# A change to a kernel

A Trainium2 kernel in raw Bass for eight cores. Each change is traced through the code before it is run; then its result is given, and at the end why.

## The inputs

From the reference program:

~~~python
kernel_name = 'mk_decoder_preln_d1_seqx_r4_022de9'
~~~

The reference program's inputs, by name, type and shape, before any split over the cores:

~~~text
x: float32 [4, 512, 1024]
ctx_4096: float32 [4, 64, 1024]
mask_SxS2_bk0: bool [512, 64]
L0_attn_ln_w: float32 [1024]
L0_attn_ln_b: float32 [1024]
L0_attn_Wq: float32 [1024, 1024]
L0_attn_Wk: float32 [256, 1024]
L0_attn_Wv: float32 [256, 1024]
L0_attn_Wo: float32 [1024, 1024]
L0_xattn_w_q: float32 [1024, 1024]
L0_xattn_w_k: float32 [256, 1024]
L0_xattn_w_v: float32 [256, 1024]
L0_xattn_w_out: float32 [1024, 1024]
L0_ffn_route_w: float32 [8, 1024]
L0_ffn_A: float32 [8, 16, 1024]
L0_ffn_Bw: float32 [8, 1024, 16]
~~~

## The kernel

This version passes the check below. Parts that the changes do not touch are left out, as marked.

~~~python
from contextlib import ExitStack
import concourse.bass as bass
from concourse import mybir
F32 = mybir.dt.float32
F16 = mybir.dt.float16
BF16 = mybir.dt.bfloat16
I32 = mybir.dt.int32
U8 = mybir.dt.uint8
ACT = mybir.ActivationFunctionType
ALU = mybir.AluOpType
AX = mybir.AxisListType
CORES = 8
P = 128
B, S, D = 4, 512, 1024
HALVES = CORES // B
SQ = S // HALVES
C = 64
H, G, DH = 32, 8, 32
R = H // G
E, LR = 8, 16
NT = S // P
QT = SQ // P
KC = D // P
KV = G * DH
# ... lines 25 to 32 left out
PAIRS = R // 2
HP = H // 2
PER_G = PAIRS * NT
STEPS = HP * NT
LATE = KC * D // 2
class Chain:
    def __init__(self, eng, sem):
        self.eng, self.sem, self.n = eng, sem, 0
    def link(self, ins):
        self.n += 1
        ins.then_inc(self.sem, 1)
        self.eng.wait_ge(self.sem, self.n)
# ... lines 45 to 49 left out
def rsqrt(eng, ch, out, v, tmp, iters=3):
# ... lines 51 to 67 left out
def norm_factors(dve, ch, norm, t):
    own = slice(t, t + 1)
    v, r = norm["va"][:, own], norm["rs"][:, own]
    tmp = norm["tmp"][:, own]
    ch.link(dve.tensor_scalar(v, norm["mv"][:, t, 1:2], EPS, None, ALU.add))
# ... lines 73 to 77 left out
    ch.link(dve.tensor_scalar(v, norm["mv"][:, t, 0:1], -1.0, None, ALU.mult))
    return dve.tensor_tensor(v, v, r, ALU.mult)
def normalise(act, z, norm, xt, t):
    return act.activation(z[:, t, :], xt[:, t, :], ACT.Identity, scale=norm["rs"][:, t:t + 1], bias=norm["va"][:, t:t + 1])
def ring_wait(eng, sem, use, ring):
    if use >= ring:
# ... lines 84 to 94 stand in the diff
    ch.link(dve.tensor_scalar(mean, total, 1.0 / size, None, ALU.mult))
    ch.link(dve.tensor_scalar(steps, pos, mean, None, ALU.mult))
    ch.link(dve.tensor_scalar(steps.bitcast(I32), steps.bitcast(I32), EXPONENT, None, ALU.bitwise_and))
    return dve.tensor_scalar(steps, steps, 1.5, None, ALU.mult)
def round_row(eng, row, step):
    return eng.tensor_scalar(row, row, step, step, ALU.add, ALU.subtract)
# ... lines 101 to 103 left out
def rows_of_wo(keep):
    places = [keep["Wo"]] + keep["late"]
    rows = [p[:].bitcast(F32).rearrange("p (j n) -> p j n", n=D) for p in places]
    return [r[:, j, :] for r in rows for j in range(r.shape[1])]
def project(nc, a, keep):
    ctx = ExitStack()
    with ctx:
        def sb(name, shape, dt):
            return ctx.enter_context(nc.sbuf_tensor("p_" + name, shape, dt))
        def sem(name):
            return ctx.enter_context(nc.semaphore("p_" + name))
        xt, wm, wr, cst, headsK, headsQ, Vs, id16 = (keep[n] for n in ("xt", "wm", "wr", "cst", "headsK", "headsQ", "Vs", "id16"))
        id32, wsum_o, pos_o = keep["id32"], keep["wsum_o"], keep["pos_o"]
        nat_o = rows_of_wo(keep)
        raw_k = sb("raw_k", [P, KC, KV], F32)
        raw_v = sb("raw_v", [P, KC, KV], F32)
# ... lines 120 to 126 stand in the diff
        ones = keep["ones"]
        magic = sb("magic", [P, 1], F32)
        junk = sb("junk", [P, 2, D], BF16)
        wsum = sb("wsum", [P, 2], F32)
        wpart = sb("wpart", [P, KC // 2], F32)
# ... lines 132 to 147 stand in the diff
        sq = sb("sq", [P, NT], F32)
# ... lines 149 to 151 left out
        psA = ctx.enter_context(nc.psum_tensor("p_psA", [P, 4, S], F32))
        psT = [ctx.enter_context(nc.psum_tensor(f"p_psT{i}", [P, S], F32)) for i in range(2)]
        psX = ctx.enter_context(nc.psum_tensor("p_psX", [P, S], F32))
        psW = ctx.enter_context(nc.psum_tensor("p_psW", [P, 5], F32))
        lnw_rows = psA[:, 0:2].rearrange("p a n -> p (a n)")
        lnb_rows = psA[:, 2:4].rearrange("p a n -> p (a n)")
        psQ = [psT[0][:], psT[1][:], psX[:], psA[:, 0]]
        GUESS_K, TOTAL_V, TOTAL_K, TOTAL_Q, GUESS_O = range(5)
        x_in = [sem(f"x_in{t}") for t in range(NT)]
        ident_in, ln_in, angles_in, pos_k_in, pos_o_in = sem("ident_in"), sem("ln_in"), sem("angles_in"), sem("pos_k_in"), sem("pos_o_in")
# ... lines 162 to 168 stand in the diff
        q_full = sem("q_full")
        guessed_k, guessed_o, nat_k_round = sem("guessed_k"), sem("guessed_o"), sem("nat_k_round")
        summed_k, summed_v, summed_q = sem("summed_k"), sem("summed_v"), sem("summed_q")
        totalled, total_read = sem("totalled"), sem("total_read")
# ... lines 173 to 176 left out
        limited = [sem(f"limited{n}") for n in range(3)]
        limited_act, limited_dve = sem("limited_act"), sem("limited_dve")
        cos_k, turned_k, k_hi, k_lo = sem("cos_k"), sem("turned_k"), sem("k_hi"), sem("k_lo")
# ... lines 180 to 191 stand in the diff
        def unit_in(u):
            n, kp = divmod(u, KP)
# ... lines 194 to 199 left out
        def own_heads(i):
# ... lines 201 to 207 stand in the diff
            return own[:, :, DH:2 * DH], turn_c[:, buf, at].rearrange("p (h d) -> p h d", d=DH), own[:, :, 0:DH]
# ... lines 209 to 216 stand in the diff
            sp.dma_start(raw_v[:], a["wvT"].rearrange("p (k n) -> p k n", k=KC)).then_inc(raw_v_in, 16)
            sp.dma_start(raw_k[:], a["wkT"].rearrange("p (k n) -> p k n", k=KC)).then_inc(raw_k_in, 16)
            for k in range(KC):
                sp.dma_start(raw_q[:, k, :], a["wqT"][:, k * D:(k + 1) * D]).then_inc(raw_q_in[k], 16)
            nat = a["wo_nat"].rearrange("(p j) n -> p j n", p=P)
            for j in range(ROWS_O):
                sp.dma_start(nat_o[j], nat[:, j, :]).then_inc(nat_o_in[j], 16)
        @block.tensor
        def _(pe):
            def total(use, chunks):
                if use == TOTAL_V:
                    pe.wait_ge(total_read, 1)
                elif use >= TOTAL_K:
                    pe.wait_ge(scaled[(WV, WK, WQ)[use - TOTAL_K]], 1)
                for i, src in enumerate(chunks):
                    mm = pe.matmul(psW[:, use:use + 1], ones[:], src, start=(i == 0), stop=(i == len(chunks) - 1))
                mm.then_inc(totalled, 1)
            def transpose_act(t):
                pe.wait_ge(q_magic, t + 1)
                for n in range(2):
                    ring_wait(pe, t_free, 2 * t + n, 2)
                    for j in range(KP):
# ... lines 239 to 271 stand in the diff
                    pe.wait_ge(limited_act, LIMITED_ON_ACT.index(u) + 1)
                elif u in LIMITED_ON_DVE:
                    pe.wait_ge(limited_dve, LIMITED_ON_DVE.index(u) + 1)
                else:
# ... lines 276 to 291 stand in the diff
                for n in range(2):
                    act.wait_ge(t_full, 2 * t + n + 1)
                    act.activation(aT[:, KP * n:KP * n + KP, t * P:(t + 1) * P], psT[n][:].rearrange("p (k q) -> p k q", k=KP),
                                   ACT.Copy, bias=-MAGIC).then_inc(t_free, 1)
# ... lines 296 to 298 left out
            def limit_unit(u):
                act.wait_ge(clipped[WQ], u + 1)
                act.activation(unit_out(u), unit_in(u), ACT.Copy, bias=-MAGIC).then_inc(limited_act, 1)
            def values_high(t):
                act.wait_ge(kv_full, t + 1)
                act.activation(Vs[:, t, :, 0:DH], psA[:, t, KV:2 * KV].rearrange("p (g d) -> p g d", g=G), ACT.Copy,
                               scale=sx[:, t:t + 1]).then_inc(v_hi, 1)
# ... lines 306 to 310 left out
            def queries_high(i):
# ... lines 312 to 315 left out
                buf, at = turn_half(i)
# ... lines 317 to 321 left out
            def sum_wq(i):
                for k in (2 * i, 2 * i + 1):
                    act.wait_ge(raw_q_in[k], 16)
                if i >= 1:
                    act.wait_ge(summed_q, i)
# ... lines 327 to 338 stand in the diff
            add_pair(raw_v[:], wsum[:, 0:1]).then_inc(summed_v, 1)
# ... lines 340 to 368 stand in the diff
                pool.wait_ge(tok_scale, t // 2 + 1)
                pool.tensor_scalar(y[t], y[t], sq[:, t:t + 1], MAGIC, ALU.mult, ALU.add).then_inc(q_magic, 1)
            def divide(n, w):
                pool.wait_ge(scaled[n], 1)
                pool.tensor_scalar(w, w, wr[:, n:n + 1], MAGIC, ALU.mult, ALU.add).then_inc(rounded[n], 1)
# ... lines 374 to 379 left out
            def limit_unit(u):
                pool.wait_ge(clipped[WQ], u + 1)
                pool.tensor_scalar(unit_out(u), unit_in(u), 1.0, -MAGIC, ALU.mult, ALU.add).then_inc(limited[WQ], 1)
            def turn_keys(t):
                pool.wait_ge(cos_k, t + 1)
                own = slice(t * KV, (t + 1) * KV)
                pool.tensor_tensor(turn_c[:, 0, own], turn_c[:, 0, own], turn_s[:, 0, own], ALU.add).then_inc(turned_k, 1)
            def keys_low():
                pool.wait_ge(k_hi, 1)
                k_ = headsK.rearrange("p t g c -> p (t g) c")
                pool.tensor_tensor(k_[:, :, 2 * DH:], turn_c[:, 0].rearrange("p (h d) -> p h d", d=DH), k_[:, :, 0:DH],
                                   ALU.subtract).then_inc(k_lo, 1)
# ... lines 392 to 398 stand in the diff
                pool.tensor_tensor(lower, whole, upper, ALU.subtract)
            pool.wait_ge(raw_v_in, 16)
            divide(WV, raw_v[:])
# ... lines 402 to 406 left out
            limit(WK, raw_k[:], Wt[:, :, 0:KV])
            to_integers(2)
            to_integers(3)
# ... lines 410 to 422 stand in the diff
            for i in range(HALF_TURNS):
# ... lines 424 to 430 left out
        def _(dve):
# ... lines 432 to 435 left out
            dve.wait_ge(ident_in, 16)
            ch.link(dve.tensor_copy(id16[:], id32[:]))
            def stats(t):
                dve.wait_ge(x_in[t], 16)
                tile_stats(dve, ch, mv[:, t, :], bn[:, t, :], xt[:, t, :], held[:, 0:1])
# ... lines 441 to 447 stand in the diff
                for _ in range(3):
# ... lines 449 to 458 left out
            def largest(t):
                add_bias(t)
                ins = dve.tensor_reduce(am[:, t:t + 1], y[t], AX.X, ALU.max, apply_absolute_value=True)
                if t % 2 == 1:
                    ch.link(ins)
# ... lines 464 to 468 left out
            def scale_of(n, use, size):
                dve.wait_ge(totalled, use + 1)
                ch.link(dve.tensor_scalar(wm[:, n:n + 1], psW[:, use:use + 1], 1.0 / size, EPS, ALU.mult, ALU.max))
                dve.reciprocal(wr[:, n:n + 1], wm[:, n:n + 1]).then_inc(scaled[n], 1)
            def clip(n, w):
                return dve.tensor_scalar(w, w, MAGIC + 1, MAGIC - 1, ALU.min, ALU.max).then_inc(clipped[n], 1)
            def clip_unit(u):
# ... lines 476 to 480 left out
                if u in LIMITED_ON_DVE:
                    dve.wait_ge(clipped[WQ], u + 1)
                    dve.tensor_scalar(unit_out(u), unit_in(u), MAGIC, None, ALU.subtract).then_inc(limited_dve, 1)
# ... lines 484 to 490 stand in the diff
            def turn_keys(t):
                dve.wait_ge(v_hi, t + 1)
                turn(psA[:, t, 0:KV], KV, sx_k[:, t:t + 1], t, 0, t * KV).then_inc(cos_k, 1)
                dve.scalar_tensor_tensor(Vs[:, t, :, DH + 1:], psA[:, t, KV:2 * KV].rearrange("p (g d) -> p g d", g=G),
                                         sx[:, t:t + 1], Vs[:, t, :, 0:DH], ALU.mult, ALU.subtract).then_inc(kv_free, 1)
            stats(0)
# ... lines 497 to 505 stand in the diff
            dve.wait_ge(total_read, GUESS_K + 1)
            ch.link(dve.tensor_scalar(step_k[:], pos_k[:], guess[:], None, ALU.mult))
            ch.link(dve.tensor_scalar(step_k[:].bitcast(I32), step_k[:].bitcast(I32), EXPONENT, None, ALU.bitwise_and))
# ... lines 509 to 526 stand in the diff
            ch.link(dve.tensor_scalar(sx_k[:], sx[:], wm[:, WK:WK + 1], 1.0 / SHRINK, ALU.mult, ALU.mult))
            dve.wait_ge(angles_in, 32)
            scale_of(WQ, TOTAL_Q, D * D)
            dve.wait_ge(scaled[WQ], 1)
# ... lines 531 to 551 stand in the diff
                    lower, whole, upper = query_parts(i)
                    dve.tensor_tensor(lower, whole, upper, ALU.subtract)
EARLY = PER_G + 6
# ... lines 555 to 557 left out
def rows_at(step):
    def before(step):
        return min(FIRST + 2 * step, EARLY + step, STEPS)
# ... lines 561 to 567 stand in the diff
NE = E * LR
# ... lines 569 to 575 stand in the diff
def dve_chunks(h):
    return 2 if h % 2 == 1 and h < HP * KC // (2 * KC - 2) or h in (HP - 4, HP - 3, HP - 1) else 1
def attend(nc, a, keep, parts):
    ctx = ExitStack()
    with ctx:
        def sb(name, shape, dt):
            return ctx.enter_context(nc.sbuf_tensor("a_" + name, shape, dt))
        def pb(name, shape, dt=F32):
            return ctx.enter_context(nc.psum_tensor("a_" + name, shape, dt))
        def sem(name):
            return ctx.enter_context(nc.semaphore("a_" + name))
        xt, Wo, wr, cst, headsK, headsQ, Vs, id16 = (keep[n] for n in ("xt", "Wo", "wr", "cst", "headsK", "headsQ", "Vs", "id16"))
        kB, vB, ctx_kv = keep["kB"], keep["vB"], keep["ctx_kv"]
        whole, z, norm, mb = (keep[n] for n in ("whole", "z", "norm", "mb"))
        wm, wsum_o, nat_o, nat_o_in = keep["wm"], keep["wsum_o"], rows_of_wo(keep), keep["nat_o_in"]
        step_o = keep["step_o"]
        junk = sb("junk", [P, 2, D], BF16)
# ... lines 593 to 597 left out
        st = sb("st", [P, ST_RING, 1 + PAIRS, S], F16)
# ... lines 599 to 601 left out
        nm = sb("nm", [P, 2, NT, PAIRS], F16)
# ... lines 603 to 612 left out
        psT = pb("psT", [P, 2 * S], F16)
        psM = [pb(f"psM{i}", [P, S]) for i in range(2)]
        psS = [pb(f"psS{i}", [P, S]) for i in range(2)]
        psC = pb("psC", [P, S])
        psO = [pb(f"psO{i}", [P, S]) for i in range(2)]
        first_banks = psM + psO + psS
        wo_sum = psC[:, 2 * C + KV:2 * C + KV + 1]
        O = [bank[:, 0:NT * (DH + 1)].rearrange("p (t c) -> p t c", t=NT) for bank in psO]
        fixed = sem("fixed")
        raw_in = [sem(f"raw_in{i}") for i in range(RAW_RING)]
        scaled, clipped, split_hi = sem("scaled"), sem("clipped"), sem("split_hi")
        done = [sem(f"done{i}") for i in range(RAW_RING)]
        wo_total, nat_o_round, summed_o, wo_scaled = (sem(n) for n in ("wo_total", "nat_o_round", "summed_o", "wo_scaled"))
        ctx_in, whole_in, ctx_full = sem("ctx_in"), sem("whole_in"), sem("ctx_full")
        t_full, t_free = sem("t_full"), sem("t_free")
# ... lines 628 to 634 stand in the diff
        o_scale, o_magic, o_int = sem("o_scale"), sem("o_magic"), sem("o_int")
# ... lines 636 to 642 stand in the diff
        t_order += [("out", t) for t in range(QT)]
        assert len(t_order) == T_USES
        t_place = {use: i for i, use in enumerate(t_order)}
# ... lines 646 to 688 left out
        def _(pe):
            def t_bank(*use):
                ring_wait(pe, t_free, t_place[use], 1)
                return psT
            def stack(g, n):
                bank = t_bank("stack", g, n)
# ... lines 695 to 697 left out
                for i in range(2):
                    for t in range(QT):
                        at = (S if n == 0 else 0) + i * SQ + t * P
                        mm = pe.transpose(bank[0:96, at:at + P], headsQ[:, t, R * g + 2 * n + i, :], id16[:])
                mm.then_inc(t_full, 1)
            def rows(w):
                g, pr, t = w // PER_G, w // NT % PAIRS, w % NT
                pe.wait_ge(t_free, t_place["stack", g, pr] + 1)
                bank, ring = bank_of(w)
                ring_wait(pe, m_free, w, ring)
                pe.matmul(bank[:], st[0:96, g % ST_RING, 1 + pr, t * P:(t + 1) * P], st[0:96, g % ST_RING, 0, :],
                          start=True, stop=True).then_inc(m_full, 1)
# ... lines 710 to 732 stand in the diff
                pe.matmul(psS[step % 2][:], st[0:97, g % ST_RING, 0, c * P:(c + 1) * P], st[0:97, g % ST_RING, 1 + pr, :],
                          start=True, stop=True).then_inc(s_full, 1)
            def weigh(h, t):
# ... lines 736 to 741 left out
                bank = O[h % 2]
# ... lines 743 to 748 left out
            def project_context(step):
# ... lines 750 to 754 left out
                for i, k in (divmod(n, KC) for n in share):
                    if i < 2:
                        mm = pe.matmul(psC[:, i * C:(i + 1) * C], wk[:, k, i * P:(i + 1) * P], cf[:, k, 0, :], start=(k == 0), stop=(k == KC - 1))
                    else:
                        mm = pe.matmul(psC[:, 2 * C:2 * C + KV], cf[:, k].rearrange("p a c -> p (a c)"), wv[:, k, :],
                                       start=(k == 0), stop=(k == KC - 1))
# ... lines 761 to 772 stand in the diff
            for step in range(STEPS):
                g, i = divmod(step, PER_G)
# ... lines 775 to 781 left out
                if i == MAX_AT and g + 1 < G:
                    max_rows(g + 1)
                if i in STACK_AT and g + 3 < G:
                    stack(g + 3, STACK_AT[i])
# ... lines 786 to 792 stand in the diff
                if CTX_AT <= step < CTX_AT + CTX_STEPS:
                    project_context(step)
# ... lines 795 to 801 stand in the diff
                for k in range(KC):
                    mm = pe.transpose(bank[:, k * P:(k + 1) * P], qi[:, t, k * P:(k + 1) * P], id16[:])
                mm.then_inc(t_full, 1)
            transpose_out(0)
            for t in range(QT):
                pe.wait_ge(t_free, t_place["out", t] + 1)
                for n in range(2):
                    use = STEPS + 2 * t + n
                    ring_wait(pe, m_free, use, 2)
                    for k in range(KC):
                        mm = pe.matmul(psM[use % 2][:], oT[:, t, k, :], Wo[:, k * D + n * S:k * D + (n + 1) * S], start=(k == 0), stop=(k == KC - 1))
# ... lines 813 to 819 stand in the diff
                act.wait_ge(t_full, t_place["stack", g, n] + 1)
                first, num = ((0, 2), (2, 1))[n]
                act.activation(st[0:96, g % ST_RING, first:first + num, :].rearrange("p a q -> p (a q)"), psT[0:96, 0:num * S],
# ... lines 823 to 834 stand in the diff
                    act.wait_ge(pv_done, h - 2)
                act.wait_ge(s_full, step + 1)
                act.activation(pt[:, h % 3, c, :], psS[step % 2][:], ACT.Exp).then_inc(s_free, 1)
            def split_high(i):
                n, at, cols = pieces[i]
# ... lines 840 to 848 stand in the diff
                wait_piece(act, i)
                if i == rounds[0]:
                    act.wait_ge(wo_scaled, 1)
                act.activation(w, w, ACT.Identity, scale=wr[:, WO:WO + 1], bias=magic[:]).then_inc(scaled, 1)
# ... lines 853 to 863 stand in the diff
                if step > 0:
                    exps(step)
                if step < 2:
                    lay_stack(2, step)
                if i == MAX_AT and g + 1 < G:
# ... lines 869 to 876 stand in the diff
                    else:
                        scale_piece(i)
            act.wait_ge(o_scale, 1)
            act.activation(y[:, 1, :], att[:, 1, :], ACT.Identity, scale=osq[:, 1:2], bias=magic[:]).then_inc(o_magic, 1)
            for t in range(QT):
                act.wait_ge(t_full, t_place["out", t] + 1)
# ... lines 883 to 910 left out
        def _(dve):
# ... lines 912 to 929 left out
            def split_low(i):
                n, at, cols = pieces[i]
                dve.wait_ge(split_hi, splits.index(i) + 1)
                dve.scalar_tensor_tensor(parts[n][1][:, at:at + cols], raw[:, i % RAW_RING, 0:cols], UP, parts[n][0][:, at:at + cols],
                                         ALU.mult, ALU.subtract).then_inc(done[i % RAW_RING], 1)
            def clip_piece(i):
                w = raw[:, i % RAW_RING, :]
                dve.wait_ge(scaled, rounds.index(i) + 1)
                dve.tensor_scalar(w, w, MAGIC + 1, MAGIC - 1, ALU.min, ALU.max).then_inc(clipped, 1)
# ... lines 939 to 946 stand in the diff
                maxima(w)
            dve.wait_ge(mask_in, 16)
            dve.tensor_scalar(mb[:], mk[:], -MASKED, MASKED, ALU.mult, ALU.add)
            for step in range(STEPS):
# ... lines 951 to 954 left out
                if h >= 1 and c < dve_chunks(h - 1):
# ... lines 956 to 963 stand in the diff
                    dve.tensor_scalar(cst[:, 3:4], wm[:, WO:WO + 1], 1.0 / QB, None, ALU.mult)
# ... lines 965 to 1001 left out
            ch.link(dve.tensor_scalar(va, norm["mv"][:, :, 1], EPS, None, ALU.add))
            rsqrt(dve, ch, rs, va, norm["tmp"][:])
            ch.link(dve.tensor_scalar(va, norm["mv"][:, :, 0], -1.0, None, ALU.mult))
# ... lines 1005 to 1009 left out
NH = 2 * R
# ... lines 1011 to 1014 left out
def finish(nc, a, keep, parts, out):
    ctx = ExitStack()
    with ctx:
        def sb(name, shape, dt):
            return ctx.enter_context(nc.sbuf_tensor("b_" + name, shape, dt))
        def pb(name, shape, dt=F32):
            return ctx.enter_context(nc.psum_tensor("b_" + name, shape, dt))
        def sem(name):
            return ctx.enter_context(nc.semaphore("b_" + name))
# ... lines 1024 to 1046 left out
        xt = keep["xt"]
# ... lines 1048 to 1066 left out
        psX = [pb(f"psX{i}", [P, S]) for i in range(2)]
        psQ = [pb(f"psQ{i}", [P, S]) for i in range(2)]
        psW = [pb(f"psW{i}", [P, S]) for i in range(2)]
        psC = pb("psC", [P, NH, C])
        psV = pb("psV", [P, S])
        O = psV[:, 0:4 * 2 * (DH + 1)].rearrange("p (a h c) -> p a h c", a=4, h=2)
        fixed = sem("fixed")
# ... lines 1074 to 1115 left out
        def _(pe):
# ... lines 1117 to 1153 left out
            def scores(u):
                t, gp = divmod(u, GP)
                if t == 0:
                    pe.wait_ge(q_free, gp + 1)
                if u == 0:
                    pe.wait_ge(fixed, 1)
                    pe.wait_ge(ctx_lo, 1)
                ring_wait(pe, c_free, u, 1)
                pe.matmul(psC[:], idb[:], bc(mb[:, t, :], 1, NH), start=True, stop=False)
                for i in range(2):
                    g = 2 * gp + i
                    q = [p[:, g, t * P:(t + 1) * P] for p in qT]
                    mm = products(psC[:, R * i:R * i + R, :], three(q, [p[:, g] for p in kB]), first=False, last=(i == 1))
                mm.then_inc(c_full, 1)
# ... lines 1168 to 1202 left out
            def expert_rows(t):
                pe.wait_ge(x_free, x_place["ln3", t, 1] + 1)
                bank = q_bank(q_exp(t))
# ... lines 1206 to 1209 left out
            def transpose_wh(t):
                pe.wait_ge(wh_ready, t + 1)
                bank = x_bank("wh", t, 0)
                pe.transpose(bank[:, 0:P], wh[:, t].rearrange("p e r -> p (e r)"), idf[:]).then_inc(x_full, 1)
            def expert_out(t, n):
                pe.wait_ge(x_free, x_place["wh", t, 0] + 1)
# ... lines 1216 to 1222 stand in the diff
            for gp in range(2):
# ... lines 1224 to 1332 left out
            def stats(t):
                tile_stats(dve, ch, norm["mv"][:, t, :], norm["bn"][:, t, :], xt[:, t, :], held[:])
# ... lines 1335 to 1421 left out
def build(nc, a, out):
    ctx = ExitStack()
    with ctx:
        def sb(name, shape, dt):
            return ctx.enter_context(nc.sbuf_tensor(name, shape, dt))
# ... lines 1427 to 1429 left out
        keep = {
            "xt": sb("xt", [P, NT, D], F32),
# ... lines 1432 to 1435 left out
            "id16": sb("id16", [P, P], F16),
            "id32": sb("id32", [P, P], F32),
            "ones": sb("ones", [P, P], F32),
            "late": [sb(f"wq_late_{p}", [P, LATE], F16) for p in ("hi", "lo")],
            "wsum_o": sb("wsum_o", [P, 1 + ROWS_O], F32),
            "pos_o": sb("pos_o_rows", [P, ROWS_O], F32),
            "step_o": sb("step_o", [P, ROWS_O], F32),
            "nat_o_in": [ctx.enter_context(nc.semaphore(f"nat_o_in{j}")) for j in range(ROWS_O)],
# ... lines 1444 to 1453 left out
        parts = {n: [sb(f"{n}_{p}", [P, cols], F16)[:] for p in ("hi", "lo")] for n, cols in SPLITS}
# ... lines 1455 to 1459 left out
def kernel(x, ctx_4096, mask_SxS2_bk0, L0_attn_ln_w, L0_attn_ln_b, L0_attn_Wq, L0_attn_Wk, L0_attn_Wv, L0_attn_Wo,
# ... lines 1461 to 1473 left out
        return ((np.arange(rows, dtype=np.float32) + np.float32(0.5)) * np.float32(D // LANES)).reshape(P, rows // P)
    shared = {
# ... lines 1476 to 1478 left out
        "woT": chunked(np.asarray(L0_attn_Wo).T),
        "wk_nat": np.asarray(L0_attn_Wk),
# ... lines 1481 to 1488 stand in the diff
        "wv": chunked(np.asarray(L0_xattn_w_v).T),
        "wout": chunked(np.asarray(L0_xattn_w_out).T),
# ... lines 1491 to 1495 left out
    for core in range(CORES):
        b, half = divmod(core, HALVES)
        own = slice(half * SQ, (half + 1) * SQ)
# ... lines 1499 to 1508 left out
~~~

## The check

Each version is built for the chip and then run in the instruction-level simulator with its race detector on. The run must end, and the outputs must be finite and agree with the reference within bounds. A version can fail by a data race, a semaphore race, a deadlock, NaN or inf, wrong values, a read of memory that it has not written, or a refusal by the build. The simulator fills memory that was never written with NaN and refuses most reads of bytes that still belong to an earlier tile.

## Change 1, to the kernel above

~~~diff
--- before.py
+++ after.py
@@ -84,11 +84,12 @@
         eng.wait_ge(sem, use - ring + 1)
 def keep_warm(pe, num, bank, lhs, rhs):
     for _ in range(num):
-        pe.matmul(bank[:], lhs, rhs, start=True, stop=True)
+        pe.matmul(bank, lhs, rhs, start=True, stop=True)
 WARM_KEYS, WARM_QUERIES, WARM_OUT, WARM_NORM = 10, 8, 10, 24
 WARM_PROJECT = 24
 WARM_TURN = (5, 7)
 WARM_EXPERT = (19, 2, 2)
+SUMS_PROJECT = 2
 WQ, WK, WV, WO = range(4)
 ROWS_K, ROWS_O = KV // P, D // P
 def spacing(dve, ch, steps, pos, mean, total, size):
@@ -120,7 +121,6 @@
         raw_q = sb("raw_q", [P, KC, D], F32)
         nat_k = sb("nat_k", [P, ROWS_K, D], F32)
         Wt = sb("Wt", [P, KC, 2 * KV + D], F16)
-        lnc = sb("lnc", [P, 2, KC], F32)
         cs = sb("cs", [P, NT, DH], F32)
         sn = sb("sn", [P, NT, DH], F32)
         pos_k = sb("pos_k", [P, ROWS_K], F32)
@@ -132,16 +132,18 @@
         wguess = sb("wguess", [P, 1], F32)
         guess = sb("guess", [P, 1], F32)
         step_k = sb("step_k", [P, ROWS_K], F32)
-        y_first = sb("y", [P, 2, D], F32)
+        y_all = sb("y", [P, NT, D], F32)
         step_o = keep["step_o"]
         aT = sb("aT", [P, KC, S], F16)
-        turn_c = sb("turn_c", [P, 2, D], F32)
+        turn_c = sb("turn_c", [P, 3, D], F32)
         turn_s = sb("turn_s", [P, 2, D], F32)
-        y = [y_first[:, 0], y_first[:, 1], turn_s[:, 0], turn_s[:, 1]]
+        lnr = turn_c[0:1, 1:3, :]
+        y = [y_all[:, t] for t in range(NT)]
         bn = sb("bn", [P, NT, 12], F32)
         mv = sb("mv", [P, NT, 2], F32)
         va = sb("va", [P, NT], F32)
         held = sb("held", [P, 1], F32)
+        moments = sb("moments", [P, QT, 3], F32)
         rs = sb("rs", [P, NT], F32)
         tmp = sb("tmp", [P, NT], F32)
         am = sb("am", [P, NT], F32)
@@ -162,7 +164,8 @@
         nat_k_in, raw_k_in, raw_v_in = sem("nat_k_in"), sem("raw_k_in"), sem("raw_v_in")
         raw_q_in = [sem(f"raw_q_in{k}") for k in range(KC)]
         fixed = sem("fixed")
-        ln_full, ln_read = sem("ln_full"), sem("ln_read")
+        ln_full, lnw_read, ln_read = sem("ln_full"), sem("lnw_read"), sem("ln_read")
+        moment, act_stats = sem("moment"), sem("act_stats")
         tok_scale, q_magic = sem("tok_scale"), sem("q_magic")
         t_full, t_free = sem("t_full"), sem("t_free")
         kv_full, kv_free = sem("kv_full"), sem("kv_free")
@@ -180,12 +183,14 @@
         cos_done, turned, turned_last, hi_done = sem("cos_done"), sem("turned"), sem("turned_last"), sem("hi_done")
         v_hi = sem("v_hi")
         nat_o_in = keep["nat_o_in"]
+        nat_o_round = sem("nat_o_round")
         dve_links = sem("dve_links")
         block = ctx.enter_context(nc.Block())
         HALF_TURNS = 2 * QT
         UNITS_Q = KC
         KP = KC // 2
         SCALED_ON_POOL = (3, 5, 7)
+        KEYS_AFTER = {3: (0, 1), 5: (2, 3)}
         LIMITED_ON_ACT = (3, 6)
         LIMITED_ON_DVE = (7,)
         LIMITED_ON_POOL = tuple(u for u in range(UNITS_Q) if u not in LIMITED_ON_ACT + LIMITED_ON_DVE)
@@ -201,7 +206,7 @@
             n, t = divmod(i, QT)
             return headsQ[:, t, n * (H // 2):(n + 1) * (H // 2)]
         def turn_half(i):
-            return (1 + i // 2) % 2, slice(i % 2 * S, (i % 2 + 1) * S)
+            return 1 + i // 2, slice(i % 2 * S, (i % 2 + 1) * S)
         def query_parts(i):
             buf, at = turn_half(i)
             own = own_heads(i)
@@ -209,8 +214,6 @@
         @block.sync
         def _(sp):
             sp.dma_start(id32[:], a["ident"]).then_inc(ident_in, 16)
-            sp.dma_start(lnc[:, 0, :], a["ln_w"]).then_inc(ln_in, 16)
-            sp.dma_start(lnc[:, 1, :], a["ln_b"]).then_inc(ln_in, 16)
             for t in range(NT):
                 sp.dma_start(xt[:, t, :], a["x"][t * P:(t + 1) * P, :]).then_inc(x_in[t], 16)
             sp.dma_start(nat_k[:], a["wk_nat"].rearrange("(p j) n -> p j n", p=P)).then_inc(nat_k_in, 16)
@@ -239,33 +242,39 @@
                         k = KP * n + j
                         mm = pe.transpose(psT[n][:, j * P:(j + 1) * P], y[t][:, k * P:(k + 1) * P], id32[:])
                     mm.then_inc(t_full, 1)
-            pe.wait_ge(ident_in, 16)
             pe.wait_ge(ln_in, 32)
-            for i, rows in enumerate((lnw_rows, lnb_rows)):
-                for k in range(KC):
-                    mm = pe.transpose(rows[:, k * P:(k + 1) * P], lnc[:, i, k:k + 1].broadcast_to([P, P]), id32[:])
+            pe.wait_ge(fixed, 2)
+            for i in range(2):
+                for n in range(2):
+                    mm = pe.matmul(psA[:, 2 * i + n], ones[0:1, :], lnr[:, i, n * S:(n + 1) * S], start=True, stop=True)
                 mm.then_inc(ln_full, 1)
-            pe.wait_ge(fixed, 2)
             pe.wait_ge(guessed_k, 1)
             total(GUESS_K, [wguess[:]])
             pe.wait_ge(summed_v, 1)
             total(TOTAL_V, [wsum[:, 0:1]])
             pe.wait_ge(summed_k, 1)
             total(TOTAL_K, [wsum[:, 1:2]])
-            for t in range(NT):
+            for t in range(QT):
                 transpose_act(t)
-            keep_warm(pe, WARM_KEYS, psX, ones[:].bitcast(F16)[:, 0:P], Wt[:, 0, 0:S])
-            pe.wait_ge(ln_read, 1)
-            pe.wait_ge(limited[WK], 1)
-            pe.wait_ge(limited[WV], 1)
-            for t in range(NT):
+            keep_warm(pe, WARM_KEYS, psX[:], ones[:].bitcast(F16)[:, 0:P], Wt[:, 0, 0:S])
+            def project_kv(t):
                 pe.wait_ge(t_free, 2 * t + 2)
                 for k in range(KC):
                     mm = pe.matmul(psA[:, t], aT[:, k, t * P:(t + 1) * P], Wt[:, k, 0:2 * KV], start=(k == 0), stop=(k == KC - 1))
                 mm.then_inc(kv_full, 1)
+            pe.wait_ge(lnw_read, 1)
+            pe.wait_ge(limited[WK], 1)
+            pe.wait_ge(limited[WV], 1)
+            project_kv(0)
             pe.wait_ge(summed_q, KC // 2)
             total(TOTAL_Q, [wpart[:, i:i + 1] for i in range(KC // 2)])
-            keep_warm(pe, WARM_QUERIES, psX, Wt[:, 0, 0:P], Wt[:, 0, 0:S])
+            project_kv(1)
+            for t in range(QT, NT):
+                transpose_act(t)
+            pe.wait_ge(ln_read, 1)
+            for t in range(QT, NT):
+                project_kv(t)
+            keep_warm(pe, WARM_QUERIES, psX[:], Wt[:, 0, 0:P], Wt[:, 0, 0:S])
             for u in range(UNITS_Q):
                 n, kp = divmod(u, KP)
                 if u in LIMITED_ON_ACT:
@@ -276,16 +285,16 @@
                     pe.wait_ge(limited[WQ], LIMITED_ON_POOL.index(u) + 1)
                 if u == KP:
                     pe.wait_ge(kv_free, 1)
+                    pe.wait_ge(guessed_o, 1)
+                    total(GUESS_O, [wsum_o[:, 0:1]])
                 for k in (2 * kp, 2 * kp + 1):
                     for t in range(QT):
                         mm = pe.matmul(psQ[2 * n + t], aT[:, k, t * P:(t + 1) * P],
                                        Wt[:, k, 2 * KV + n * S:2 * KV + (n + 1) * S], start=(k == 0), stop=(k == KC - 1))
                         if k == KC - 1:
                             mm.then_inc(q_full, 1)
-            pe.wait_ge(guessed_o, 1)
-            total(GUESS_O, [wsum_o[:, 0:1]])
             pe.wait_ge(cos_done, 1)
-            keep_warm(pe, WARM_PROJECT, psT[0], Wt[:, 0, 0:P], Wt[:, 0, 0:S])
+            keep_warm(pe, WARM_PROJECT, psT[0][:], Wt[:, 0, 0:P], Wt[:, 0, 0:S])
         @block.scalar
         def _(act):
             def lay_act(t):
@@ -327,12 +336,26 @@
                 else:
                     act.wait_ge(summed_k, 1)
                 add_pair(raw_q[:, 2 * i:2 * i + 2, :], wpart[:, i:i + 1]).then_inc(summed_q, 1)
+            def moments_of(t):
+                act.wait_ge(x_in[t], 16)
+                own = moments[:, t - QT]
+                act.activation(junk[:, t % 2, :], xt[:, t, :], ACT.Copy, scale=-1.0 / D, accum_out=own[:, 0:1]).then_inc(moment, 1)
+                act.wait_ge(moment, t - QT + 1)
+                act.activation(junk[:, t % 2, :], xt[:, t, :], ACT.Square, bias=own[:, 0:1], accum_out=own[:, 1:2]).then_inc(act_stats, 1)
+            def sum_wo(j):
+                act.wait_ge(nat_o_round, j + 1)
+                act.activation(junk[:, j % 2, :], nat_o[j], ACT.Abs, accum_out=wsum_o[:, 1 + j:2 + j])
+            act.dma_start(lnr[:, 0, :], a["ln_w"].unsqueeze(0)).then_inc(ln_in, 16)
+            act.dma_start(lnr[:, 1, :], a["ln_b"].unsqueeze(0)).then_inc(ln_in, 16)
             act.dma_start(pos_k[:], a["pos_k"]).then_inc(pos_k_in, 16)
+            act.wait_ge(fixed, 2)
+            moments_of(2)
+            moments_of(3)
             act.dma_start(cs[:], a["cos"].rearrange("(t p) d -> p t d", p=P)).then_inc(angles_in, 16)
             act.dma_start(sn[:], a["sin"].rearrange("(t p) d -> p t d", p=P)).then_inc(angles_in, 16)
             act.dma_start(pos_o[:], a["pos_o"]).then_inc(pos_o_in, 16)
-            act.wait_ge(fixed, 2)
             act.wait_ge(nat_k_in, 16)
+            act.wait_ge(act_stats, QT)
             add_pair(nat_k[:], wguess[:]).then_inc(guessed_k, 1)
             act.wait_ge(raw_v_in, 16)
             act.wait_ge(guessed_k, 1)
@@ -340,29 +363,31 @@
             act.wait_ge(nat_k_round, ROWS_K)
             act.wait_ge(summed_v, 1)
             add_pair(nat_k[:], wsum[:, 1:2]).then_inc(summed_k, 1)
-            sum_wq(0)
-            lay_act(0)
-            sum_wq(1)
-            lay_act(1)
-            sum_wq(2)
-            lay_act(2)
+            for i in range(3):
+                sum_wq(i)
+            for t in range(QT):
+                lay_act(t)
             sum_wq(3)
-            lay_act(3)
             act.wait_ge(scaled[WQ], 1)
             for u in range(UNITS_Q):
                 if u not in SCALED_ON_POOL:
                     scale_unit(u)
-                if u in (1, 2, 4, 6):
-                    values_high((1, 2, 4, 6).index(u))
+                if u in (1, 2):
+                    lay_act(QT + u - 1)
+                if u == KP - 1:
+                    act.wait_ge(nat_o_in[0], 16)
+                    act.wait_ge(summed_q, KC // 2)
+                    act.activation(junk[:, 0, :], nat_o[0], ACT.Abs, accum_out=wsum_o[:, 0:1]).then_inc(guessed_o, 1)
+                if u in KEYS_AFTER:
+                    for t in KEYS_AFTER[u]:
+                        values_high(t)
                 if u - 1 in LIMITED_ON_ACT:
                     limit_unit(u - 1)
-            act.wait_ge(pos_o_in, 16)
-            act.wait_ge(nat_o_in[0], 16)
-            act.wait_ge(summed_q, KC // 2)
-            act.activation(junk[:, 0, :], nat_o[0], ACT.Abs, accum_out=wsum_o[:, 0:1]).then_inc(guessed_o, 1)
             keys_high()
             for i in range(HALF_TURNS):
                 queries_high(i)
+                if i < SUMS_PROJECT:
+                    sum_wo(i)
         @block.gpsimd
         def _(pool):
             def to_integers(t):
@@ -392,7 +417,7 @@
             def turn_queries(i):
                 pool.wait_ge(cos_done, i + 1)
                 buf, at = turn_half(i)
-                pool.tensor_tensor(turn_c[:, buf, at], turn_c[:, buf, at], turn_s[:, buf, at], ALU.add).then_inc(turned, 1)
+                pool.tensor_tensor(turn_c[:, buf, at], turn_c[:, buf, at], turn_s[:, buf % 2, at], ALU.add).then_inc(turned, 1)
             def queries_low(i):
                 pool.wait_ge(hi_done, i + 1)
                 lower, whole, upper = query_parts(i)
@@ -410,13 +435,13 @@
             pool.wait_ge(scaled[WQ], 1)
             scale_unit(3)
             limit_unit(0)
+            limit_unit(1)
             scale_unit(5)
-            limit_unit(1)
             limit_unit(2)
+            turn_keys(0)
+            turn_keys(1)
             scale_unit(7)
             limit_unit(4)
-            turn_keys(0)
-            turn_keys(1)
             limit_unit(5)
             turn_keys(2)
             turn_keys(3)
@@ -441,7 +466,7 @@
             def weigh_centred(t):
                 if t == 0:
                     dve.wait_ge(ln_full, 2)
-                dve.scalar_tensor_tensor(y[t], xt[:, t, :], mv[:, t, 0:1], lnw_rows, ALU.subtract, ALU.mult)
+                return dve.scalar_tensor_tensor(y[t], xt[:, t, :], mv[:, t, 0:1], lnw_rows, ALU.subtract, ALU.mult)
             def ln_factors():
                 ch.link(dve.tensor_scalar(va[:], mv[:, :, 1], 1.0 + EPS, EPS * EPS, ALU.mult, ALU.add))
                 ch.link(dve.tensor_scalar(rs[:].bitcast(I32), va[:].bitcast(I32), -0.5, RSQRT_SEED, ALU.mult, ALU.add))
@@ -484,7 +509,7 @@
             def turn(src, width, scale, t, buf, at):
                 n, hd = width // DH, DH // 2
                 src = src.rearrange("p (h d) -> p h d", d=DH)
-                c_, s_ = (b_[:, buf, at:at + width].rearrange("p (h d) -> p h d", d=DH) for b_ in (turn_c, turn_s))
+                c_, s_ = (b_[:, at:at + width].rearrange("p (h d) -> p h d", d=DH) for b_ in (turn_c[:, buf], turn_s[:, buf % 2]))
                 dve.scalar_tensor_tensor(c_, src, scale, bc(cs[:, t, :], 1, n), ALU.mult, ALU.mult)
                 dve.scalar_tensor_tensor(s_[:, :, 0:hd], src[:, :, hd:DH], scale, bc(sn[:, t, 0:hd], 1, n), ALU.mult, ALU.mult)
                 return dve.scalar_tensor_tensor(s_[:, :, hd:DH], src[:, :, 0:hd], scale, bc(sn[:, t, hd:DH], 1, n), ALU.mult, ALU.mult)
@@ -497,9 +522,13 @@
             stats(1)
             weigh_centred(0)
             weigh_centred(1)
-            stats(2)
-            stats(3)
+            dve.wait_ge(act_stats, QT)
+            dve.tensor_scalar(mv[:, QT:, 0], moments[:, :, 0], -1.0, None, ALU.mult)
+            ch.link(dve.tensor_scalar(mv[:, QT:, 1], moments[:, :, 1], 1.0 / D, None, ALU.mult))
             ln_factors()
+            weigh_centred(2)
+            weigh_centred(3).then_inc(lnw_read, 1)
+            dve.wait_ge(lnw_read, 1)
             dve.wait_ge(pos_k_in, 16)
             dve.wait_ge(totalled, GUESS_K + 1)
             dve.tensor_scalar(guess[:], psW[:, GUESS_K:GUESS_K + 1], 1.0 / (D * KV), None, ALU.mult).then_inc(total_read, 1)
@@ -509,18 +538,16 @@
             ch.link(dve.tensor_scalar(step_k[:], step_k[:], 1.5, None, ALU.mult))
             for j in range(ROWS_K):
                 round_row(dve, nat_k[:, j, :], step_k[:, j:j + 1]).then_inc(nat_k_round, 1)
+            scale_of(WV, TOTAL_V, D * KV)
             largest(0)
+            scale_of(WK, TOTAL_K, D * KV)
             largest(1)
             token_scales(0)
-            scale_of(WV, TOTAL_V, D * KV)
-            weigh_centred(2)
-            weigh_centred(3)
-            scale_of(WK, TOTAL_K, D * KV)
-            largest(2)
             dve.wait_ge(rounded[WV], 1)
             clip(WV, raw_v[:])
             dve.wait_ge(rounded[WK], 1)
             clip(WK, raw_k[:])
+            largest(2)
             largest(3)
             token_scales(1)
             dve.wait_ge(scaled[WK], 1)
@@ -531,21 +558,26 @@
             ch.link(dve.tensor_scalar(sx_q[:], sx[:, 0:QT], wm[:, WQ:WQ + 1], DH**-0.5 / SHRINK, ALU.mult, ALU.mult))
             for u in range(UNITS_Q):
                 clip_unit(u)
-                if u >= 3 and u < 7:
-                    turn_keys(u - 3)
+                if u in KEYS_AFTER:
+                    for t in KEYS_AFTER[u]:
+                        turn_keys(t)
+            dve.wait_ge(totalled, GUESS_O + 1)
+            dve.wait_ge(pos_o_in, 16)
+            ch.link(spacing(dve, ch, step_o[:], pos_o[:], guess[:], psW[:, GUESS_O:GUESS_O + 1], D * P))
             for i in range(HALF_TURNS):
                 buf, at = turn_half(i)
-                if i == 2:
-                    dve.wait_ge(k_lo, 1)
+                if i == QT:
+                    dve.wait_ge(turned_k, NT)
                 dve.wait_ge(q_full, i + 1)
                 turn(psQ[i], S, sx_q[:, i % QT:i % QT + 1], i % QT, buf, at.start).then_inc(cos_done, 1)
+                if i < SUMS_PROJECT:
+                    dve.wait_ge(nat_o_in[i], 16)
+                    round_row(dve, nat_o[i], step_o[:, i:i + 1]).then_inc(nat_o_round, 1)
                 if i == HALF_TURNS - 1:
                     dve.wait_ge(cos_done, i + 1)
-                    dve.tensor_tensor(turn_c[:, buf, at], turn_c[:, buf, at], turn_s[:, buf, at], ALU.add).then_inc(turned_last, 1)
+                    dve.tensor_tensor(turn_c[:, buf, at], turn_c[:, buf, at], turn_s[:, buf % 2, at], ALU.add).then_inc(turned_last, 1)
             ch.link(dve.tensor_scalar(cst[:, 1:2], wm[:, WV:WV + 1], 1.0 / SHRINK, None, ALU.mult))
             dve.tensor_scalar(cst[:, 2:3], cst[:, 1:2], QB, None, ALU.mult)
-            dve.wait_ge(totalled, GUESS_O + 1)
-            spacing(dve, ch, step_o[:], pos_o[:], guess[:], psW[:, GUESS_O:GUESS_O + 1], D * P)
             for i in range(HALF_TURNS):
                 if low_on_dve(i):
                     dve.wait_ge(hi_done, i + 1)
@@ -561,7 +593,7 @@
     return range(before(step), before(step + 1))
 LOAD_LAG = 3
 ST_RING = 4
-T_USES = 2 * G + G + QT
+T_USES = 2 * G + PAIRS + G - 1 + QT
 PIECE = D
 RAW_RING = 3
 UP = 64.0
@@ -569,7 +601,7 @@
 SPLITS = (("wq", KC * D - LATE), ("ra", KC * (NE + E)))
 STREAM = (("wq", KC * D - LATE), ("ra", KC * (NE + E)), ("woT", KC * D))
 STREAM_STEPS = STEPS - 4
-ROUNDS_EARLY, SUMS_EARLY, SUM_STEPS, TOTAL_AT = 4, 3, (1, 3, 5, 7, 9), 12
+TOTAL_AT = 12
 WHOLE = (("wk", KC * KV), ("wv", KC * KV), ("bw", D))
 CTX_AT, CTX_STEPS = STEPS // 4, STEPS * 3 // 4 - 1
 EARLY_PAIRS = HP - 4
@@ -628,7 +660,6 @@
         m_full, m_free = sem("m_full"), sem("m_free")
         s_full, s_free = sem("s_full"), sem("s_free")
         zeroed = sem("zeroed")
-        max_laid = sem("max_laid")
         max_row = [sem(f"max_row{i}") for i in range(2)]
         lo_dve, lo_pool = sem("lo_dve"), sem("lo_pool")
         pv_done, o_free = sem("pv_done"), sem("o_free")
@@ -636,7 +667,7 @@
         mask_in, ln_scale = sem("mask_in"), sem("ln_scale")
         dve_links = sem("dve_links")
         block = ctx.enter_context(nc.Block())
-        t_order = [("stack", 0, 0), ("stack", 0, 1), ("stack", 1, 0), ("max", 0), ("stack", 1, 1), ("stack", 2, 0), ("stack", 2, 1)]
+        t_order = [("stack", 0, 0), ("stack", 0, 1), ("first_max", 0), ("first_max", 1), ("stack", 1, 0), ("stack", 1, 1), ("stack", 2, 0), ("stack", 2, 1)]
         assert rows_at(2).stop >= 2 * PER_G and rows_at(1).stop <= 2 * PER_G
         for g in range(G):
             t_order += [("max", g + 1)] * (g + 1 < G) + [("stack", g + 3, n) for n in range(2) if g + 3 < G]
@@ -710,23 +741,21 @@
             def max_rows(g):
                 pe.wait_ge(m_free, PER_G * (g + 1))
                 bank = t_bank("max", g)
-                if g == 0:
-                    for pr in range(PAIRS):
-                        for t in range(NT):
-                            mm = pe.transpose(bank[0:1, pr * S + t * P:pr * S + (t + 1) * P], nm[:, 0, t, pr:pr + 1], id16[:])
-                    mm.then_inc(t_full, 1)
-                    return
                 for t in range(NT):
                     mm = pe.transpose(bank[0:PAIRS, t * P:(t + 1) * P], nm[:, g % 2, t, :], id16[:])
+                mm.then_inc(t_full, 1)
+            def first_max_rows(pr):
+                pe.wait_ge(m_free, NT * (pr + 1))
+                bank = t_bank("first_max", pr)
+                for t in range(NT):
+                    mm = pe.transpose(bank[0:1, t * P:(t + 1) * P], nm[:, 0, t, pr:pr + 1], id16[:])
                 mm.then_inc(t_full, 1)
             def scores(step):
                 g, pr, c = step // PER_G, step // NT % PAIRS, step % NT
                 if step == 0:
                     pe.wait_ge(fixed, 2)
-                if step == 0:
-                    pe.wait_ge(max_laid, PAIRS - 1)
-                elif step == PER_G - NT:
-                    pe.wait_ge(t_free, t_place["max", 0] + 1)
+                if step < PER_G and c == 0:
+                    pe.wait_ge(t_free, t_place["first_max", pr] + 1)
                 elif step % PER_G == 0:
                     pe.wait_ge(max_row[g % 2], 16 * PAIRS * ((g + 1) // 2))
                 ring_wait(pe, s_free, step, 2)
@@ -761,12 +790,15 @@
                 if step == CTX_AT + CTX_STEPS - 1:
                     mm.then_inc(ctx_full, 1)
             stack(0, 0)
+            for w in range(NT):
+                rows(w)
             stack(0, 1)
-            for w in range(PER_G):
+            for w in range(NT, PER_G):
                 rows(w)
+            first_max_rows(0)
+            scores(0)
+            first_max_rows(1)
             stack(1, 0)
-            max_rows(0)
-            scores(0)
             stack(1, 1)
             for w in range(PER_G, FIRST):
                 rows(w)
@@ -786,7 +818,7 @@
                 if h >= 2:
                     weigh(h - 2, c)
                 if step == TOTAL_AT:
-                    pe.wait_ge(summed_o, ROWS_O)
+                    pe.wait_ge(summed_o, ROWS_O - SUMS_PROJECT)
                     for j in range(ROWS_O):
                         mm = pe.matmul(wo_sum, keep["ones"][:], wsum_o[:, 1 + j:2 + j], start=(j == 0), stop=(j == ROWS_O - 1))
                     mm.then_inc(wo_total, 1)
@@ -795,7 +827,7 @@
             for h in range(HP - 2, HP):
                 for t in range(NT):
                     weigh(h, t)
-            keep_warm(pe, WARM_OUT, psS[0], st[0:96, 0, 0, 0:P], st[0:96, 0, 0, :])
+            keep_warm(pe, WARM_OUT, psS[0][:], st[0:96, 0, 0, 0:P], st[0:96, 0, 0, :])
             def transpose_out(t):
                 pe.wait_ge(o_int, t + 1)
                 bank = t_bank("out", t)
@@ -813,7 +845,7 @@
                     mm.then_inc(m_full, 1)
                     if t == 0 and n == 0:
                         transpose_out(1)
-            keep_warm(pe, WARM_NORM, psS[0], st[0:96, 0, 0, 0:P], st[0:96, 0, 0, :])
+            keep_warm(pe, WARM_NORM, psS[0][:], st[0:96, 0, 0, 0:P], st[0:96, 0, 0, :])
         @block.scalar
         def _(act):
             def lay_stack(g, n):
@@ -823,12 +855,10 @@
                                ACT.Copy).then_inc(t_free, 1)
             def lay_max(g):
                 act.wait_ge(t_full, t_place["max", g] + 1)
-                if g == 0:
-                    for pr in range(PAIRS):
-                        act.activation(st[96:97, 0, 1 + pr, :], psT[0:1, pr * S:(pr + 1) * S],
-                                       ACT.Copy).then_inc(t_free if pr == PAIRS - 1 else max_laid, 1)
-                    return
                 act.activation(ms[:, g % 2, :], psT[0:PAIRS, 0:S], ACT.Copy).then_inc(t_free, 1)
+            def lay_first_max(pr):
+                act.wait_ge(t_full, t_place["first_max", pr] + 1)
+                act.activation(st[96:97, 0, 1 + pr, :], psT[0:1, 0:S], ACT.Copy).then_inc(t_free, 1)
             def exps(step):
                 h, c = divmod(step, NT)
                 if h >= 3 and c == 0:
@@ -840,9 +870,9 @@
                 wait_piece(act, i)
                 act.activation(parts[n][0][:, at:at + cols], raw[:, i % RAW_RING, 0:cols], ACT.Copy, scale=UP).then_inc(split_hi, 1)
             def sum_wo(j):
-                act.wait_ge(nat_o_round, j + 1)
-                if j >= 2:
-                    act.wait_ge(summed_o, j - 1)
+                act.wait_ge(nat_o_round, j - SUMS_PROJECT + 1)
+                if j >= SUMS_PROJECT + 2:
+                    act.wait_ge(summed_o, j - SUMS_PROJECT - 1)
                 act.activation(junk[:, j % 2, :], nat_o[j], ACT.Abs, accum_out=wsum_o[:, 1 + j:2 + j]).then_inc(summed_o, 1)
             def scale_piece(i):
                 w = raw[:, i % RAW_RING, :]
@@ -853,11 +883,10 @@
             act.wait_ge(fixed, 1)
             lay_stack(0, 0)
             lay_stack(0, 1)
+            lay_first_max(0)
+            exps(0)
+            lay_first_max(1)
             lay_stack(1, 0)
-            for j in range(SUMS_EARLY):
-                sum_wo(j)
-            lay_max(0)
-            exps(0)
             lay_stack(1, 1)
             for step in range(STEPS):
                 g, i = divmod(step, PER_G)
@@ -869,8 +898,8 @@
                     lay_max(g + 1)
                 if i in STACK_AT and g + 3 < G:
                     lay_stack(g + 3, STACK_AT[i])
-                if step in SUM_STEPS:
-                    sum_wo(SUMS_EARLY + SUM_STEPS.index(step))
+                if 1 <= step <= ROWS_O - SUMS_PROJECT:
+                    sum_wo(SUMS_PROJECT + step - 1)
                 for i in pieces_at(step):
                     if i in splits:
                         split_high(i)
@@ -939,8 +968,6 @@
             def round_wo(j):
                 dve.wait_ge(nat_o_in[j], 16)
                 round_row(dve, nat_o[j], step_o[:, j:j + 1]).then_inc(nat_o_round, 1)
-            for j in range(ROUNDS_EARLY):
-                round_wo(j)
             for w in range(PER_G):
                 maxima(w)
             for w in range(PER_G, FIRST):
@@ -956,8 +983,8 @@
                     low(h - 1, c)
                 if h >= 3 and c == 2:
                     divide(h - 3)
-                if step < ROWS_O - ROUNDS_EARLY:
-                    round_wo(ROUNDS_EARLY + step)
+                if SUMS_PROJECT + step < ROWS_O:
+                    round_wo(SUMS_PROJECT + step)
                 if step == TOTAL_AT:
                     dve.wait_ge(wo_total, 1)
                     weight_scale(dve, ch, wm, wr, WO, wo_sum, D * D).then_inc(wo_scaled, 1)
@@ -1216,7 +1243,7 @@
                 bank = w_bank("expert", t, n)
                 pe.matmul(bank[:], whT[:, t, :], bw[:, n * S:(n + 1) * S], start=True, stop=True).then_inc(w_full, 1)
             def fill(num):
-                keep_warm(pe, num, psC, parts["wq"][0][:, 0:P], parts["wq"][0][:, 0:S].rearrange("p (h c) -> p h c", c=C))
+                keep_warm(pe, num, psC[:], parts["wq"][0][:, 0:P], parts["wq"][0][:, 0:S].rearrange("p (h c) -> p h c", c=C))
             for t in range(QT):
                 transpose_z("ln", t)
                 fill(WARM_TURN[t])
@@ -1481,8 +1508,8 @@
         "wo_nat": np.asarray(L0_attn_Wo),
         "pos_k": positions(KV),
         "pos_o": positions(D),
-        "ln_w": np.ascontiguousarray(np.asarray(L0_attn_ln_w).reshape(KC, P).T),
-        "ln_b": np.ascontiguousarray(np.asarray(L0_attn_ln_b).reshape(KC, P).T),
+        "ln_w": np.asarray(L0_attn_ln_w),
+        "ln_b": np.asarray(L0_attn_ln_b),
         "ident": np.eye(P, dtype=np.float32),
         "wq": np.ascontiguousarray(chunked(np.asarray(L0_xattn_w_q).T).reshape(P, KC, G, P).transpose(0, 2, 1, 3).reshape(P, -1)),
         "wk": chunked(np.asarray(L0_xattn_w_k).T),
~~~

### Trace

1. Hunks in order.
 - `keep_warm`: the bank is now passed as an AP. `SUMS_PROJECT = 2` is added.
 - `lnc` goes. `y` becomes `y_all` [P,4,D] (+8 KiB), `turn_c` gets three buffers (+4 KiB), `lnr` aliases `turn_c[0:1, 1:3]`, and `moments` is new.
 - New semaphores: `lnw_read`, `moment`, `act_stats`, `nat_o_round`. `KEYS_AFTER` is added and `turn_half` gives buffers 1 and 2.
 - SP loses the ln DMAs; ACT gains them.
 - PE: ln rows by K=1 matmuls, transposes split 0,1 then 2,3, `project_kv` split, GUESS_O moved to u==4.
 - ACT: `moments_of`, `sum_wo`, reordered `lay_act` and `values_high`.
 - Pool: `turn_s[:, buf % 2]`, reordered limits and turns.
 - DVE: moments to `mv`, reordered scales, clips and turns, early `round_row` of nat_o.
 - attend: `first_max`, the `T_USES` constant, shorter sums. finish: `psC[:]`. Inputs: ln_w and ln_b as rows.

2. ln rows. `lnr[:, i, n*S:(n+1)*S]` is [1,512] fp32 and `ones[0:1, :]` is [1,128]; each output is one bank, psA 0 to 3. PE waits `ln_in` 32 (two DMAs of 16) and `fixed` 2. `turn_c[:, 1]` is next written by `turn` after `q_full` 1, which the same PE raises later than these matmuls. Since PE matmuls finish in program order, that alias closes.

3. Moments. For t=2 `own[:,0]` = sum(-x/1024) = -mean. ACT waits `moment` 1, then Square with that bias sums (x-mean)^2; t=3 waits `moment` 2. DVE waits `act_stats` 2 and sets mv0 = -(-mean) and mv1 = sum/1024. The link on the second `tensor_scalar` covers both before `ln_factors`. junk rows 0 and 1 are protected before `add_pair` by `act.wait_ge(act_stats, QT)`. The values and order hold.

4. psA reuse. `weigh_centred(3).then_inc(lnw_read, 1)` is the last of four reads of banks 0 and 1, and the VectorE queue is strict FIFO. PE waits `lnw_read` 1 before `project_kv(0)` and `(1)` write those banks. Banks 2 and 3 (lnb) are written after `ln_read` 1. The line that raises `ln_read` is left out.

5. What went with the moved PE lines? In the old code four `transpose_act` calls stood in front of `keep_warm(pe, WARM_KEYS, psX, ones..., Wt[:, 0, 0:S])`. The last waits `q_magic` 4. On Pool the printed order is `limit(WK, raw_k[:], Wt[:, :, 0:KV])`, `to_integers(2)`, `to_integers(3)`, so `q_magic` 3 and 4 came after the WK write of Wt in Pool's queue. That was what put the warm-up read after the write.

6. The new code runs `for t in range(QT): transpose_act(t)`, so t=0 waits `q_magic` 1 and t=1 waits `q_magic` 2. Then comes `keep_warm(pe, WARM_KEYS, psX[:], ones[:].bitcast(F16)[:, 0:P], Wt[:, 0, 0:S])`, ten matmuls whose moving operand is Wt[:, 0, 0:512]. Columns 0 to 255 are the WK part. The waits `limited[WK]` 1 and `limited[WV]` 1 stand after this call, in front of `project_kv(0)`.

7. Could `q_magic` 2 still imply the WK write? `to_integers(2)` and `(3)` directly follow `limit(WK, ...)`, and `to_integers(0)`, `(1)` must give the first two counts. Lines 402 to 406 are left out, but they precede `limit(WK, ...)`, and the lines printed after `to_integers(3)` contain no other `to_integers`. So counts 1 and 2 come before `limit(WK)` in Pool's queue and carry nothing about it.

8. Could another PE wait cover it? Up to the call PE has waited on `fixed`, `ln_in`, `guessed_k`, `summed_v`, `summed_k`, `total_read`, `scaled[WV]`, `q_magic` 2 and `t_free` (uses 2 and 3, so values 1 and 2). `t_free` comes from `lay_act(0)` on ACT, behind `sum_wq(0..2)`, which wait on DMAs and ACT's own semaphores. `scaled[WV]` comes from DVE before `clip(WK)`. None follows `limit(WK)`, which itself needs DVE's `clip(WK, raw_k[:])`, placed after `token_scales(0)`. The read of Wt by PE and the write by Pool are therefore unordered.

9. Does it matter that psX is scratch? psX is later overwritten with `start=True` as `psQ[2]`, so values need not suffer, but the Wt access itself remains a conflict. In time, Pool's `limit(WK)` covers 2048 elements per partition after `to_integers(1)`, while PE needs only eight transposes and one evacuation, so the two overlap or the read comes first. The first read may even meet never-written Wt bytes.

10. Deadlock walk of the rest. ACT at u=1 and u=2 `lay_act(2)`, `(3)` need PE's transposes, fed by `q_magic` 3 and 4 after `token_scales(1)`. `values_high(0)`, `(1)` at u=3 need `kv_full` 2, produced earlier on PE. DVE `turn_keys(0)` follows `clip_unit(3)`, whose scaling Pool issues first. PE at u=4 waits `kv_free` 1 and `guessed_o` 1, both upstream. No cycle shows.

11. Query turns. i=0,1 use `turn_c` 1 with `turn_s` 1; i=2,3 use `turn_c` 2 with `turn_s` 0, which Pool's `turn_keys` read, closed by `dve.wait_ge(turned_k, NT)`. `turn_c` 0 stays whole for `keys_low`, so dropping `k_lo` is covered.

12. attend. `T_USES` = 16+2+7+2 = 27; `t_order` gives 8 + 7 + 10 + 2 = 27. Scores at steps 0 and 4 wait on `first_max` evacuations. `nat_o_round` there starts at 0 and ACT waits j-2+1, which matches. The SBUF total cannot be formed, since parts of `keep` are left out.

13. Weighing: steps 5 to 8 give an unordered pair on Wt, PE's warm-up read against Pool's `limit(WK)` write, on every schedule. Reading unwritten bytes is the same fault seen another way, dependent on timing. The forecast is a data race reported on Wt.

Verdict before the run: it fails with a data race (chance of passing: 8 in 100).

### Result

The version read memory that it had not written, or went out of bounds.

~~~text
RuntimeError: Attempt to read data for sbuf tensor p_Wt (id: 24) accessed memory that's partially uninitialized
~~~

## Trying a fix

Steps 5 to 8 found this fault: the message's p_Wt is `Wt`, and `keep_warm(pe, WARM_KEYS, ...)` reads its columns 0 to 511 with nothing ordering it after Pool's writes. Both `limited` waits must precede it. Likewise `scores(0)` lost `m_free` 8; `psS[0]` likely needs 5.

~~~diff
--- before.py
+++ after.py
@@ -257,4 +257,6 @@
             for t in range(QT):
                 transpose_act(t)
+            pe.wait_ge(limited[WK], 1)
+            pe.wait_ge(limited[WV], 1)
             keep_warm(pe, WARM_KEYS, psX[:], ones[:].bitcast(F16)[:, 0:P], Wt[:, 0, 0:S])
             def project_kv(t):
@@ -264,6 +266,4 @@
                 mm.then_inc(kv_full, 1)
             pe.wait_ge(lnw_read, 1)
-            pe.wait_ge(limited[WK], 1)
-            pe.wait_ge(limited[WV], 1)
             project_kv(0)
             pe.wait_ge(summed_q, KC // 2)
@@ -755,4 +755,5 @@
                 if step == 0:
                     pe.wait_ge(fixed, 2)
+                    pe.wait_ge(m_free, NT + 1)
                 if step < PER_G and c == 0:
                     pe.wait_ge(t_free, t_place["first_max", pr] + 1)
~~~

The two waits are the ones `project_kv(0)` already relied on, so all 512 columns are written before the warm-up reads them, and Pool's writes need nothing that PE issues later. The added `m_free` wait of 5 needs only `rows(4)`, issued earlier, and the DVE maxima. The build already passed, so space is no risk. What remains is a hidden fault in the reordered projections or the new `first_max` sequence, whose helpers are partly left out. Chance of passing: 80 in 100.

The patched version passed the check.

The run confirms that with both `limited` waits before the warm-up the check passes (not run on a chip). It cures the read but gives up warm-up matmuls during Pool's limits. "Both `limited` waits must precede it" is too strong: an operand outside `Wt`, such as `ones`, would do. That the WV columns were unordered, and that `psS[0]` needs `m_free` 5, rests on left-out lines; no run tested the `m_free` wait alone.

## Why change 1 failed

The rule comes from the code's waits: of Pool's own work, a wait on one of Pool's counts vouches only for what Pool queued before raising it. Before the change the fourth `transpose_act` waited for `q_magic` 4, which Pool raises after `limit(WK, raw_k[:], Wt[:, :, 0:KV])`, so even a dummy matmul found its operand written.

The same rule applies to `scores(0)`. Before the change it stood behind `max_rows(0)`, which waits for `m_free` 8. `first_max_rows(0)` waits only for `m_free` 4. In `psM + psO + psS` the bank `psS[0]` is the fifth, so if the left-out `bank_of` takes the banks in that order, `rows(4)` fills it and DVE may still be reading it when `scores(0)` writes. No run showed this fault.

On a chip, psX is scratch, later rewritten by `psQ[2]` with `start=True`, which the PSUM page of the Trainium skill says overwrites. Stale bytes from the warm-up would not reach an output, so for `Wt` mainly the checker objects.

The trace in hindsight. Steps 5 to 8 found the right line and the lost wait. Step 13 chose the wrong class: its pair is indeed unordered on every schedule, and the unwritten read does depend on timing, but it forecast a data race report where the simulator refused the unwritten read. Step 9 had already noted that PE needs little before the read and that it "may even meet never-written Wt bytes". Its "one evacuation" is low: `ring_wait(pe, t_free, 2 * t + n, 2)` makes t=1 wait for `t_free` 1 and 2, the two evacuations of `lay_act(0)`.

Step 9's "overlap or the read comes first" should have been followed: if the read comes first, part of the 512 columns is unwritten, and the simulator refuses such a read when it executes. An overlap alone would not settle it; what counts is whether the read comes first. Step 7 looked at WK only; columns 256 to 511 depend on the WV limit, whose line is not printed.

Step 12 accepted that steps 0 and 4 wait for the `first_max` evacuations without asking which `m_free` count the old `max_rows(0)` had carried for the bank that `scores(0)` writes. The patched version adds a wait there.

To carry over. When a loop in front of a matmul, dummy or not, is shortened, list what its last wait implied about that matmul's operands. If an operand's first write was covered only that way, the pair is unordered, and where the read runs first the report is a read of unwritten memory.
